# A change to a kernel

A Trainium2 kernel in raw Bass. Each change is traced through the code before it is run; then its result is given, and at the end why.

## The inputs

The reference program's inputs, by name, type and shape:

~~~text
x: float32 [32, 128, 128]
ctx_1024: float32 [32, 128, 128]
mask_BxS2_ff0: float32 [32, 128]
g_xattn: float32 [1]
g_ffn: float32 [1]
L0_xattn_wq: float32 [128, 128]
L0_xattn_bq: float32 [128]
L0_xattn_wk: float32 [128, 128]
L0_xattn_bk: float32 [128]
L0_xattn_wv: float32 [128, 128]
L0_xattn_bv: float32 [128]
L0_xattn_wo: float32 [128, 128]
L0_xattn_bo: float32 [128]
L0_ffn_gate_w: float32 [128, 8]
L0_ffn_w1: float32 [8, 128, 512]
L0_ffn_w3: float32 [8, 128, 512]
L0_ffn_w2: float32 [8, 512, 128]
~~~

## The kernel

This version passes the check below. Parts that the changes do not touch are left out, as marked.

~~~python
from contextlib import ExitStack
import numpy as np
import concourse.bass as bass
from concourse import mybir
P = 128
F32 = mybir.dt.float32
BF16 = mybir.dt.bfloat16
I32 = mybir.dt.int32
U32 = mybir.dt.uint32
ALU = mybir.AluOpType
ACT = mybir.ActivationFunctionType
AX = mybir.AxisListType
# ... lines 13 to 17 left out
def build(nc, x, ctx_in, mask_in, g_xattn, g_ffn, wq, bq, wk, bk, wv, bv, wo, bo, gate_w, w1, w3, w2, out):
    B, S, D = x.shape
    E, _, F = w1.shape
    assert S == P and D == P
    DK = D // H
    T = B * S
    GB = 4
    NG = B // GB
    GT = GB * S
    FC = F // P
    SCALE = float(1.0 / np.sqrt(DK))
# ... lines 29 to 35 left out
    assert WINDOW == QUART and 2 * GLOBAL == QUART and ROWS_K + PARTS <= WIN_AT[1] and ROWS_X <= P
# ... lines 37 to 41 left out
    NT = 2 * T // P + E - 1
    CAP = T + P
    XW = D + 2
    X_IDX, X_GATE = D, D + 1
    XE = D + E + 1
    X_MEAN = XE - 1
# ... lines 48 to 54 stand in the diff
    with ExitStack() as stack:
        def sb(name, shape, dt=F32):
            return stack.enter_context(nc.sbuf_tensor(name, shape, dt))
        def sem(name):
            return stack.enter_context(nc.semaphore(name))
# ... lines 60 to 66 left out
        stats = sb_early("stats", [P, B, 6])
        mv = sb_early("mv", [P, B, 2])
        rstd = sb_early("rstd", [P, B])
        std_x = sb_early("std_x", [P, B])
        shift = sb_early("shift", [P, B])
        cg = sb_early("cg", [P, 2, GB, D])
        xn = sb_early("xn", [P, 2, GB, D])
        xnT = sb_early("xnT", [P, 2, GT])
        ctxT = sb_early("ctxT", [P, 2, GT])
        qkf = sb_early("qkf", [P, 2, 2, GT])
        early.close()
# ... lines 78 to 84 stand in the diff
        tile_e = sb("tile_e", [P, NT], I32)
        stays = sb("stays", [P, NT])
        behind = sb("behind", [P, NT], I32)
        tile_r = sb("tile_r", [P, NT], I32)
        assert E == NG and 2 * PARTS * GT * 2 == (2 * F + FC * D) * 4
        EW = 2 * F + FC * D
        w_sb_all = sb("w_all", [P, E, EW])
        parts = w_sb_all[:].bitcast(BF16).rearrange("p g (n t) -> p g n t", t=GT)
        ident = sb("ident", [P, P])
# ... lines 94 to 102 left out
        iota_t = sb("iota_t", [P, NT])
        ones_s = sb("ones_s", [P, 2 * E])
# ... lines 105 to 110 stand in the diff
        wo_x = sb("wo_x", [P, XE])
        bo_x = sb("bo_x", [P, XE])
        gate_c = sb("gate_c", [P, E + 1])
        minus_mean = sb("minus_mean", [P, P])
        w_by_dim = {n: sb(f"w_by_dim_{n}", [P, D]) for n in ("q", "k")}
# ... lines 116 to 119 left out
        bv_row = sb("bv_row", [P, D])
        oT = sb("oT", [P, 2 * P])
        gates = sb("gates", [P, 2])
        tg = sb("tg", [P, 2])
        mrow = sb("mrow", [B, S])
# ... lines 125 to 130 stand in the diff
        rsplit = sb("rsplit", [P, 2, P // H, H])
        upper = rsplit[:].bitcast(BF16).rearrange("p u a (h w) -> p u a h w", w=2)
# ... lines 133 to 140 left out
        small_loaded = sem("small_loaded")
        WEIGHTS = 4
# ... lines 143 to 148 stand in the diff
        gates_ready = sem("gates_ready")
        xn_written = sem("xn_written")
# ... lines 151 to 157 left out
        split1 = sem("split1")
        parts_ready = sem("parts_ready")
# ... lines 160 to 186 left out
        def ctx_at(g):
# ... lines 188 to 190 left out
            return pT[:].rearrange("p h s -> p (h s)")[:, (slot - 2) * GT:(slot - 1) * GT]\
                .rearrange("p (b d) -> p b d", d=D)
# ... lines 193 to 207 left out
        def ps_qk(g, u):
            if isinstance(g, int) and g == NG - 1:
                return ps2[:, 0:2]
            return ps2[:, 2:4] if u == 0 else ps1
        def part(g, n):
            return parts[:, g, n:2 * PARTS - n:2 * PARTS - 1 - 2 * n]
        def project_sync(sp):
            x_v = x.rearrange("b s d -> s b d")
            def load_x(i):
                n = B // XCH
# ... lines 218 to 249 left out
        def window_rows(pool):
# ... lines 251 to 275 left out
            pool.affine_select(out=span, in_=span, compare_op=ALU.is_ge, fill=0.0, base=-QUART,
                               pattern=[[0, QUART]], channel_multiplier=1).then_inc(win_ready, 1)
# ... lines 278 to 283 stand in the diff
            for m in (ident, ident_b):
                pool.affine_select(out=m[:], in_=m[:], compare_op=ALU.not_equal, fill=1.0, base=0,
                                   pattern=[[-1, P]], channel_multiplier=1).then_inc(ident_ready, 1)
            window_rows(pool)
            pool.memset(minus_mean[:], -1.0 / D).then_inc(mean_ready, 1)
            pool.memset(gate_c[:, E:E + 1], -1.0 / D).then_inc(mean_ready, 1)
            pool.wait_ge(proj_loaded, 16 * PROJ)
            for n, scale in (("q", SCALE), ("k", 1.0)):
                pool.tensor_scalar(w_by_dim[n][:].rearrange("p (d h) -> p d h", h=H),
                                   w_sb[n][:].rearrange("p (h d) -> p d h", d=DK), scale, 0.0, ALU.mult, ALU.add)\
                    .then_inc(by_dim_ready, 1)
            pool.memset(va[:, :, :, DK:VW], 1.0)
# ... lines 296 to 303 left out
            def last_part(g):
                pool.wait_ge(split1, g * 2 + 2)
                pool.tensor_tensor(part(g, 2), qkf[:, g % 2], part(g, 1), ALU.subtract).then_inc(parts_ready, 1)
            pool.memset(wmask[:], 0.0).then_inc(pool_step, 1)
            pool.memset(tri[:], 1.0).then_inc(pool_step, 1)
# ... lines 309 to 314 stand in the diff
            pool.wait_ge(pool_step, 5)
            pool.memset(to_next[:, E - 1:E], -float((E - 1) * EW))
            pool.memset(to_next[:, 2 * E - 1:2 * E], 0.0)
            pool.memset(starts[:, 2 * E:2 * E + 1], float(E * CAP))
# ... lines 319 to 328 left out
            for t, pattern, base, mult in ((iota_e, [[1, E]], 0, 0), (cap_e, [[CAP, E]], 0, 0),
                                           (iota_t, [[1, NT]], 0, 0), (idx_f, [[0, 2], [S, GB]], 0, 1)):
                pool.iota(t[:], pattern, base=base, channel_multiplier=mult, allow_small_or_imprecise_dtypes=True)
            for g in range(NG - 2):
                if g == 1:
# ... lines 334 to 342 stand in the diff
                .then_inc(proj_loaded, 16)
            def std(i):
                n = B // XCH
                act.wait_ge(var_ready, i + 1)
                nc.scalar.activation(std_x[:, i * n:(i + 1) * n], mv[:, i * n:(i + 1) * n, 1], ACT.Sqrt)\
                    .then_inc(std_ready, 1)
            act.dma_start(wo_x[:, 0:D], wo).then_inc(router_loaded, 16)
            act.dma_start(bo_x[:, 0:D], bo.partition_broadcast(P)).then_inc(router_loaded, 16)
# ... lines 351 to 358 left out
            def copy_turned(g, u):
                act.wait_ge(ctx_turned, g + 1)
                nc.scalar.copy(ctxT[:, u], ps2[:, 1]).then_inc(turned_copied, 1)
                act.wait_ge(xn_turned, g + 1)
                nc.scalar.copy(xnT[:, u], ps2[:, 0]).then_inc(turned_copied, 1)
# ... lines 364 to 369 left out
            def normalise(g, u):
                act.wait_ge(shift_ready, g // 2 + 1)
                if g >= 2:
                    act.wait_ge(xn_turned, g - 1)
                for j in range(GB):
                    b = g * GB + j
                    nc.scalar.activation(xn[:, u, j], xs[:, b], ACT.Identity, bias=shift[:, b:b + 1],
                                         scale=rstd[:, b:b + 1]).then_inc(xn_written, 1)
            normalise(0, 0)
            normalise(1, 1)
# ... lines 380 to 383 left out
            nc.scalar.copy(gate_c[:, 0:E], psy[:, 0:E]).then_inc(router_ready, 1)
            nc.scalar.copy(oT[:], psy[:, P:3 * P]).then_inc(router_ready, 1)
            copy_turned(1, 1)
            normalise(2, 0)
# ... lines 388 to 392 left out
            normalise(3, 1)
# ... lines 394 to 396 left out
            normalise(4, 0)
# ... lines 398 to 400 left out
            for g in range(3, NG - 2):
                copy_turned(g + 1, (g + 1) % 2)
                normalise(g + 2, g % 2)
# ... lines 404 to 406 left out
        def project_vector(dve):
            def statistics(i):
                n = B // XCH
# ... lines 410 to 416 left out
                nc.vector.tensor_scalar(mv[:, i * n:(i + 1) * n, 1], mv[:, i * n:(i + 1) * n, 1], EPS, None,
                                        ALU.add).then_inc(var_ready, 1)
            def invert(i):
                n = B // XCH
# ... lines 421 to 436 left out
            def bias_v(g):
                dve.wait_ge(v_done, g + 1)
                nc.vector.tensor_tensor(
# ... lines 440 to 442 left out
                    ALU.add).then_inc(v_copied, 1)
            def split(g, u):
# ... lines 445 to 454 left out
                nc.vector.tensor_copy(part(g, 1), qkf[:, u]).then_inc(split1, 1)
# ... lines 456 to 475 left out
        def project_tensor(pe):
            def turn(g, u, between=None):
# ... lines 478 to 489 left out
            def project(g, u):
# ... lines 491 to 496 left out
                if not (isinstance(g, int) and g == 0):
# ... lines 498 to 502 left out
            def turn_router():
                pe.wait_ge(router_loaded, 16 * ROUTER)
                pe.wait_ge(mean_ready, 2)
                nc.tensor.matmul(psy[:, 0:E], ident[:], gate_sb[:], start=True, stop=False)
                nc.tensor.matmul(psy[:, 0:E], minus_mean[:], gate_sb[:], start=False, stop=True)
                nc.tensor.transpose(psy[:, P:2 * P], wo_x[:, 0:D], ident[:])
                nc.tensor.transpose(psy[:, 2 * P:3 * P], bo_x[:, 0:D], ident[:]).then_inc(router_turned, 1)
            def project_gates(g, u):
                pe.wait_ge(router_ready, 2)
                if not (isinstance(g, int) and g == 0):
# ... lines 513 to 518 left out
            turn(0, 0, turn_router)
            turn(1, 1)
            pe.wait_ge(proj_loaded, 16 * PROJ)
            pe.wait_ge(by_dim_ready, 2)
            for g in range(NG - 2):
                project(g, g % 2)
                project_gates(g, g % 2)
                turn(g + 2, g % 2)
# ... lines 527 to 531 left out
        squares = sb("squares", [P, D])
# ... lines 533 to 543 left out
        ed = sb("ed", [P, GB])
        ed1 = sb("ed1", [P, GB])
# ... lines 546 to 567 left out
        res_done = sem("res_done")
# ... lines 569 to 572 left out
        xr_ready = sem("xr_ready")
        xr_copied = sem("xr_copied")
        choice_step = sem("choice_step")
# ... lines 576 to 581 stand in the diff
        oh_summed = sem("oh_summed")
        gates_written = sem("gates_written")
        pos_ready = sem("pos_ready")
        rows_ready = sem("rows_ready")
        scattered = [sem(f"scattered{u}") for u in range(2)]
        AHEAD = 3
        UNROLL = 2 * GB
        LOOPS = B // UNROLL - 2
# ... lines 590 to 595 left out
        class At:
            def __init__(self, it, c):
# ... lines 598 to 603 left out
                self.turn = it * (UNROLL // GB // 2) + c // GB // 2
                self.known = isinstance(it, int)
            def plus(self, n):
                return At(self.it, self.c + n)
            def exists(self):
                return not self.known or 0 <= self.b < B
            def is_past(self, n):
                return not self.known or self.b >= n
        def batches(eng, step):
            for c in range(UNROLL):
                step(At(0, c))
            with eng.Fori(1, 1 + LOOPS) as it:
                for c in range(UNROLL):
                    step(At(it, c))
            for c in range(UNROLL):
                step(At(B // UNROLL - 1, c))
        class Group:
            def __init__(self, at, less):
# ... lines 622 to 624 left out
                self.known = at.known
            def exists(self):
                return not self.known or 0 <= self.g < NG
            def is_past(self, n):
                return not self.known or self.g >= n
        def route(at, phase):
            g = Group(at, 1)
            return g if at.j == phase and g.exists() else None
        def stand_alone(eng):
            eng.sem_inc(wait_passed[eng is nc.gpsimd], 1)
        AFTER = At(B // UNROLL - 1, UNROLL)
        LAST = Group(AFTER, 1)
        LATE = 18
        COUNTED = B - 2 * GB
        BEGUN = NG - 2
        PLANNING = tuple(COUNTED + n for n in range(1, 5))
        def begin_sums(sp, groups, n):
            sp.wait_ge(res_done, groups.stop * GB)
# ... lines 643 to 645 left out
        def attend_sync(sp):
            def load_weights(e, n):
# ... lines 648 to 655 left out
                else:
                    to = w_sb_all[:, e, 2 * F:].rearrange("p (c d) -> p c d", d=D)
# ... lines 658 to 680 left out
        def attend_tensor(pe, project_group, project_gates):
# ... lines 682 to 685 left out
            def score_max(at, banks=range(NB)):
                col = at.j * S
                if at.j % 2 == 0 and 0 in banks:
                    pe.wait_ge(qk_loaded[at.u][at.j // 2], at.turn * (16 * LOADS) + 16 * LOADS)
# ... lines 690 to 698 left out
            def turn_max(at):
                pe.wait_ge(npart_ready, at.b + 1)
                if at.is_past(3) and (r := route(at.plus(-3), 2)):
                    pe.wait_ge(rank_taken, r.g + 1)
                if at.known and at.b == COUNTED + 3:
# ... lines 704 to 706 left out
                if at.is_past(4):
                    pe.wait_ge(res_done, at.b - 3)
                elif at.known and at.b == 0:
                    pe.wait_ge(router_ready, 4)
                nc.tensor.transpose(ps_np, rsplit[:, at.c % 2].rearrange("p a h -> p (a h)"), ident[:])\
# ... lines 712 to 738 left out
            def turn_values(at):
                pe.wait_ge(oT_ready, at.b + 1)
                for n in range(2):
                    ins = nc.tensor.transpose(psm[:, n * P:(n + 1) * P], oT[:, n * P:(n + 1) * P], ident[:])
                ins.then_inc(o_turned, 1)
            def turn_attn(at):
                pe.wait_ge(attn_ready, at.b + 1)
                if at.is_past(1):
                    pe.wait_ge(res_done, at.b)
                if at.plus(3).exists():
                    pe.wait_ge(npT_ready, at.b + 4)
                nc.tensor.transpose(ps_aT, attn[:].rearrange("p h d -> p (h d)"), ident[:]).then_inc(attn_turned, 1)
            def project(at, before=None):
                pe.wait_ge(attnT_ready, at.b + 1)
                if before:
                    before()
# ... lines 755 to 767 left out
                pe.wait_ge(oh_summed, groups + 1)
                nc.tensor.matmul(ps_l[:, 0:E], ones_b[:], oh_sum[:], start=True, stop=True).then_inc(counted, 1)
# ... lines 770 to 778 stand in the diff
                    pe.wait_ge(rank_taken, NG - 1)
                    pe.wait_ge(res_done, B)
                    ranks(LAST)
                elif t == 9:
                    pe.wait_ge(rank_taken, NG)
                    count(NG)
            def step(at):
                last, ahead = at.plus(-1), at.plus(AHEAD)
                if at.exists():
                    score(at)
                if at.is_past(1) and last.exists():
                    turn_values(last)
                if ahead.exists():
# ... lines 792 to 797 stand in the diff
                    score_max(ahead, range(2, 3))
                if at.is_past(1) and last.exists():
                    turn_attn(last)
# ... lines 801 to 804 left out
                if at.is_past(1) and last.exists():
                    if (r := route(at, 2)):
                        project(last, lambda: ranks(r))
                    elif at.known and at.b == COUNTED:
                        project(last, lambda: count(EARLY))
                    else:
                        project(last)
# ... lines 812 to 828 left out
            return after, late
        def attend_scalar(act, first_part):
            def copy_max(at):
# ... lines 832 to 834 left out
                nc.scalar.copy(npT[:, at.c % 2], ps_np_upper[0:PARTS * H]).then_inc(npT_ready, 1)
# ... lines 836 to 846 left out
            def copy_values(at):
                act.wait_ge(pv_done, at.b + 1)
                nc.scalar.copy(oT[:], psm[:, 0:2 * P]).then_inc(oT_ready, 1)
            def copy_attn(at):
                act.wait_ge(attn_turned, at.b + 1)
                nc.scalar.copy(attnT[:], ps_aT).then_inc(attnT_ready, 1)
            def norm_rows(r, half):
                act.wait_ge(r_pool, r.g * 3 + 3)
                for j in range(half * (GB // 2), (half + 1) * (GB // 2)):
                    nc.scalar.activation(xr[:, r.u, 0, j, 0:D], xs[:, r.g * GB + j], ACT.Identity,
                                         bias=shift2[:, j:j + 1], scale=rstd2[:, j:j + 1]).then_inc(xr_ready, 1)
            def copy_choice(r):
                act.wait_ge(xr_ready, (r.g + 1) * GB)
                nc.scalar.copy(xr[:, r.u, 1, :, 0:D], xr[:, r.u, 0, :, 0:D]).then_inc(xr_copied, 1)
            def square(at):
                if at.is_past(1):
                    act.wait_ge(squared, at.b)
                act.wait_ge(res_done, at.b + 1)
                nc.scalar.activation(squares[:], xs[:, at.b], ACT.Square, bias=xs_all[:, at.b, X_MEAN:XE],
                                     accum_out=var2[:, at.u, at.j:at.j + 1]).then_inc(squared, 1)
            def odds(r):
                act.wait_ge(gap_ready, r.g + 1)
                nc.scalar.activation(ed[:], ed[:], ACT.Exp).then_inc(odds_ready, 1)
            def step(at):
                last, ahead = at.plus(-1), at.plus(AHEAD)
                if at.is_past(1) and last.exists():
                    copy_values(last)
# ... lines 874 to 876 left out
                if (r := route(at, 3)):
                    odds(r)
# ... lines 879 to 884 stand in the diff
                    norm_rows(r, 0)
                if (r := route(at, 3)):
                    norm_rows(r, 1)
                    copy_choice(r)
                if at.is_past(2):
# ... lines 890 to 908 stand in the diff
            nc.scalar.copy(wo_x[:, D:XE], psy[:, 0:E + 1]).then_inc(router_ready, 1)
            nc.scalar.copy(bo_x[:, D:XE], psy[:, P:P + E + 1]).then_inc(router_ready, 1)
# ... lines 911 to 914 left out
            return after, late
        def attend_vector(dve, bias_v, split, take_gates):
# ... lines 917 to 924 left out
            def residual(at):
# ... lines 926 to 928 left out
                nc.vector.scalar_tensor_tensor(out=xs_all[:, at.b], in0=ps_y, scalar=tg[:, 0:1], in1=xs_all[:, at.b],
                                               op0=ALU.mult, op1=ALU.add).then_inc(res_done, 1)
# ... lines 931 to 942 left out
            def normalise(at):
                dve.wait_ge(o_turned, at.b + 1)
                nc.vector.reciprocal(rden[:], ps_on[:, :, DK]).then_inc(rden_ready, 1)
                dve.wait_ge(rden_ready, at.b + 1)
                nc.vector.tensor_tensor(attn[:], ps_on[:, :, 0:DK], rden[:].unsqueeze(2).to_broadcast([P, H, DK]),
                                        ALU.mult).then_inc(attn_ready, 1)
            gbe = [P, GB, E]
            kgbe = [P, 2, GB, E]
            def choose(r, part):
                before = r.g * (2 * GB + 3)
                if part == 0:
                    nc.vector.tensor_copy(lg[:], xs_all[:, bass.ds(r.g * GB, GB), D:D + E]).then_inc(choice_step, 1)
                    dve.wait_ge(choice_step, before + 1)
# ... lines 956 to 958 left out
                elif part == 1:
                    dve.wait_ge(choice_step, before + GB + 1)
# ... lines 961 to 965 left out
                    nc.vector.tensor_tensor(ed[:], top[:, :, 1], top[:, :, 0], ALU.subtract).then_inc(choice_step, 1)
                else:
                    dve.wait_ge(choice_step, before + 2 * GB + 2)
# ... lines 969 to 971 left out
                    dve.wait_ge(choice_step, before + 2 * GB + 3)
                    nc.vector.tensor_tensor(ohb[:], oh[:, 0], oh[:, 1], ALU.add).then_inc(oh_ready, 1)
            def scale_gap(r):
                dve.wait_ge(r_pool, r.g * 3 + 2)
                nc.vector.tensor_tensor(ed[:], ed[:], rstd2[:], ALU.mult).then_inc(gap_ready, 1)
            def take_ranks(r):
                dve.wait_ge(ranked, r.g + 1)
                nc.vector.tensor_tensor(rank[:], ps_l.rearrange("p (b e) -> p b e", e=E),
                                        cap_e[:].unsqueeze(1).to_broadcast(gbe), ALU.add).then_inc(rank_taken, 1)
                dve.wait_ge(rank_taken, r.g + 1)
            def places(r, part):
                if part == 0:
                    nc.vector.tensor_tensor(tmp[:], oh[:], rank[:].unsqueeze(1).to_broadcast(kgbe), ALU.mult)
                    nc.vector.tensor_reduce(new_oh[:], ohb[:].rearrange("p b e -> p e b"), AX.X, ALU.add)\
                        .then_inc(place_step, 1)
                elif part == 1:
                    dve.wait_ge(place_step, r.g * 4 + 1)
                    nc.vector.tensor_reduce(posf[:], tmp[:], AX.X, ALU.add).then_inc(place_step, 1)
                    nc.vector.tensor_tensor(oh_sum[:], oh_sum[:], new_oh[:], ALU.add).then_inc(oh_summed, 1)
                else:
                    dve.wait_ge(odds_ready, r.g + 1)
                    nc.vector.tensor_scalar(ed1[:], ed[:], 1.0, None, ALU.add).then_inc(place_step, 1)
                    dve.wait_ge(place_step, r.g * 4 + 3)
                    nc.vector.reciprocal(ed1[:], ed1[:]).then_inc(place_step, 1)
            def step(at):
# ... lines 997 to 1010 stand in the diff
                    if part == 2:
                        split_max(ahead if ahead.exists() else None, out)
                        if (r := route(at, 2)):
                            take_ranks(r)
                            scale_gap(r)
                        if at.known and at.b == COUNTED:
                            dve.wait_ge(counted, 1)
                            nc.vector.tensor_copy(cnt[:], ps_l[:, 0:E]).then_inc(count_taken, 1)
                    if chosen:
                        choose(chosen, part)
                    if placed:
                        places(placed, part)
                if at.known and at.b in PLANNING:
                    plan_sure(dve, PLANNING.index(at.b))
            def after(part):
                if part == 0:
                    normalise(AFTER.plus(-1))
                else:
                    residual(AFTER.plus(-1))
            def late(t):
                if 2 <= t <= 4:
                    choose(LAST, t - 2)
                elif t == 6:
# ... lines 1034 to 1040 stand in the diff
            split(NG - 2, 0)
            bias_v(NG - 2)
            take_gates(NG - 2)
# ... lines 1044 to 1054 left out
            return after, late
        def attend_gpsimd(pool, last_part):
            def add_bias(g):
                rows = xs_all[:, bass.ds(g * GB, GB)]
                pool.tensor_tensor(rows, rows, bo_x[:].unsqueeze(1).to_broadcast([P, GB, XE]), ALU.add)\
                    .then_inc(bias_added, 1)
            def copy_v(at):
# ... lines 1062 to 1064 left out
                pool.tensor_copy(vst[:, at.c % 2].rearrange("p i (s w) -> p (i s) w", w=VS)[:, :, 0:VW],
                                 va[:, at.b]).then_inc(vst_ready, 1)
            def route_std(r):
                pool.wait_ge(squared, (r.g + 1) * GB)
                stand_alone(pool)
                pool.tensor_scalar(rstd2[:], var2[:, r.u], 1.0 / D, EPS, ALU.mult, ALU.add).then_inc(r_pool, 1)
                pool.wait_ge(r_pool, r.g * 3 + 1)
                pool.tensor_tensor(rstd2[:], rstd2[:], minus_half[:], ALU.pow).then_inc(r_pool, 1)
# ... lines 1073 to 1075 left out
            def route_tokens(r):
                pool.tensor_copy(xr_u[:, r.u, :, :, X_IDX], idx_f[:]).then_inc(rows_ready, 1)
                pool.wait_ge(rows_ready, r.g * 2 + 1)
                stand_alone(pool)
# ... lines 1080 to 1087 stand in the diff
                    .then_inc(gates_written, 1)
                pool.wait_ge(gates_written, r.g * 2 + 1)
                stand_alone(pool)
                pool.tensor_tensor(xr[:, r.u, 1, :, X_GATE], xr[:, r.u, 0, :, X_GATE], ed[:], ALU.mult)\
                    .then_inc(gates_written, 1)
            def scatter(r, rows):
# ... lines 1094 to 1098 left out
                for n in rows:
                    j, k = n // 2, n % 2
                    pool.indirect_dma_start(
                        out=rows_d, out_offset=bass.IndirectOffsetOnAxis(ap=pos[:, r.u, k, j:j + 1], axis=0),
                        in_=xr[:, r.u, k, j], in_offset=None).then_inc(scattered[r.u], 16)
# ... lines 1104 to 1109 left out
            def step(at):
                sent = Group(at, 2)
                if at.plus(1).exists():
                    copy_v(at.plus(1))
                if at.known and at.b + 1 < NG:
                    add_bias(at.b + 1)
                if (r := route(at, 2)):
                    route_std(r)
                    route_tokens(r)
                if at.known and at.b == 2:
                    padding_rows()
                if sent.exists():
                    if at.j == 0:
                        place_rows(sent)
                    scatter(sent, (range(0, 2), range(2, 5), range(5, 7), range(7, 8))[at.j])
                if at.j == 3 and sent.exists() and (not at.known or sent.g + 2 < NG):
                    pool.wait_ge(scattered[sent.u], sent.half * (2 * GB * 16) + 2 * GB * 16)
# ... lines 1127 to 1133 left out
            pool.tensor_scalar(bo_x[:], bo_x[:], tg[:, 0:1], 0.0, ALU.mult, ALU.add).then_inc(pool_step, 1)
            pool.wait_ge(pool_step, 9)
            add_bias(0)
            def late(t):
                n = t - (LATE - 2 * GB)
                if t < GB:
# ... lines 1140 to 1145 stand in the diff
                place_rows(Group(AFTER, 2))
                scatter(Group(AFTER, 2), range(GB))
                route_std(LAST)
                route_tokens(LAST)
            batches(pool, step)
            return after, late
# ... lines 1152 to 1163 left out
        assert SURE < NT and (NT - SURE) * 2 * E <= GT * H // 4
# ... lines 1165 to 1175 left out
        def tiles_of(dve, rounding):
            plan_then(dve, nc.vector.tensor_scalar(cnt_f[:], cnt[:], float(rounding), None, ALU.add))
# ... lines 1178 to 1180 left out
        def run_ends(dve, n):
            plan_then(dve, nc.vector.tensor_tensor_scan(run_end[:, 0:n], ones_s[:, 0:n], runs[:, 0:n], 0.0,
                                                        ALU.mult, ALU.add))
            plan_then(dve, nc.vector.scalar_tensor_tensor(out=jump[:, 0:n], in0=runs[:, 0:n], scalar=-float(P),
                                                          in1=starts[:, 1:n + 1], op0=ALU.mult, op1=ALU.add))
            plan_then(dve, nc.vector.tensor_tensor(jump[:, 0:n], jump[:, 0:n], starts[:, 0:n], ALU.subtract))
        def place_tiles(dve, lo, hi, n, part):
            shape = [P, hi - lo, n]
            is_past, by = (t[:, 0:(hi - lo) * n].rearrange("p (t n) -> p t n", n=n) for t in (past, past_by))
            if part == 0:
# ... lines 1191 to 1194 left out
            elif part == 1:
                plan_then(dve, nc.vector.tensor_reduce(tile_ef[:, lo:hi], by, AX.X, ALU.add))
# ... lines 1197 to 1200 left out
                plan_then(dve, nc.vector.tensor_scalar(stays[:, at:hi], stays[:, at:hi], -16.0, 16.0,
                                                       ALU.mult, ALU.add))
                plan_then(dve, nc.vector.tensor_copy(behind[:, at:hi], stays[:, at:hi]))
            elif part == 2:
                plan_then(dve, nc.vector.tensor_tensor(by, is_past, jump[:, 0:n].unsqueeze(1).to_broadcast(shape),
                                                       ALU.mult))
            else:
                plan_then(dve, nc.vector.tensor_reduce(tile_f[:, lo:hi], by, AX.X, ALU.add))
                plan_then(dve, nc.vector.scalar_tensor_tensor(out=tile_f[:, lo:hi], in0=iota_t[:, lo:hi],
                                                              scalar=float(P), in1=tile_f[:, lo:hi],
                                                              op0=ALU.mult, op1=ALU.add))
                nc.vector.tensor_copy(tile_r[:, lo:hi], tile_f[:, lo:hi]).then_inc(planned, 1)
                dve.wait_ge(planned, 1 if lo == 0 else 2)
        def plan_sure(dve, part):
            if part == 0:
                dve.wait_ge(count_taken, 1)
                tiles_of(dve, 0)
            elif part == 1:
                plan_then(dve, nc.vector.tensor_copy(runs[:, 0:E], nt_f[:]))
                plan_then(dve, nc.vector.tensor_copy(starts[:, 0:E], cap_e[:]))
                plan_then(dve, nc.vector.scalar_tensor_tensor(out=starts[:, E:2 * E], in0=nt_f[:], scalar=float(P),
                                                              in1=cap_e[:], op0=ALU.mult, op1=ALU.add))
                run_ends(dve, E)
            else:
                dve.wait_ge(scored, (B - GB) * NB)
                for n in range(2 * part - 4, 2 * part - 2):
                    place_tiles(dve, 0, SURE, E, n)
        def plan_rest(dve, part):
            if part == 0:
                dve.wait_ge(counted, 2)
                plan_then(dve, nc.vector.tensor_copy(cnt[:], ps_l[:, 0:E]))
                plan_then(dve, nc.vector.tensor_tensor(end_f[:], cnt[:], cap_e[:], ALU.add))
                nc.vector.tensor_copy(end_i[:], end_f[:]).then_inc(end_ready, 1)
            elif part == 1:
                tiles_of(dve, P - 1)
            elif part == 2:
                plan_then(dve, nc.vector.tensor_tensor(runs[:, E:2 * E], nt_f[:], runs[:, 0:E], ALU.subtract))
                run_ends(dve, 2 * E)
            elif part <= 6:
                place_tiles(dve, SURE, NT, 2 * E, part - 3)
# ... lines 1241 to 1250 left out
        xg_u = xg[:].bitcast(U32)
# ... lines 1252 to 1255 left out
        xg_loaded = [sem(f"xg_loaded{u}") for u in range(RING)]
        xg_turned = sem("xg_turned")
        xgT_ready = sem("xgT_ready")
        gate_done = sem("gate_done")
        up_done = sem("up_done")
        w13_ready = sem("w13_ready")
        silu_done = sem("silu_done")
# ... lines 1263 to 1275 stand in the diff
                for c in range(lo, lo + RING):
                    step(it * RING + c, c % RING, it + c // RING)
            for t in range(lo + turns * RING, hi):
                step(t, t % RING, t // RING)
        def expert(eng, t):
# ... lines 1281 to 1287 stand in the diff
                w_sb_all[:].rearrange("p e f -> p (e f)")[:, bass.ds(expert(dve, t), 2 * F)])\
                .then_inc(w13_ready, 1)
        def experts_sync(sp):
# ... lines 1291 to 1297 stand in the diff
                sp.wait_ge(scattered[u], len(range(u, EARLY, 2)) * (2 * GB * 16))
            for t in range(RING):
                load(t, t, 0)
            begin_sums(sp, range(BEGUN, NG), 1)
            tiles(sp, load, RING, SURE)
            plan_sync(sp)
            tiles(sp, load, SURE, NT)
# ... lines 1305 to 1307 left out
        def copy_out(eng, half):
            rows = out.rearrange("b s d -> (b s) d")
            at = slice(half * (T // 2), (half + 1) * (T // 2))
# ... lines 1311 to 1322 stand in the diff
                for n, (bank, done) in enumerate(((ps_a, gate_done), (ps_b, up_done))):
                    for c in range(FC):
                        ins = nc.tensor.matmul(bank[u % 2][:, c * P:(c + 1) * P], w13[:, u % 2, n, c * P:(c + 1) * P],
                                               xgT[:], start=True, stop=True)
                    ins.then_inc(done, 1)
            def down(t, u, at):
                pe.wait_ge(hid_ready, t + 1)
                pe.wait_ge(yt_ready, t + 1)
                for c in range(FC):
                    ins = nc.tensor.matmul(ps_d, hidT[:, u % 2, c * P:(c + 1) * P],
                                           w_sb_all[:].rearrange("p e f -> p (e f)")[:, bass.ds(at + 2 * F + c * D, D)],
                                           start=(c == 0), stop=(c == FC - 1))
                ins.then_inc(down_done, 1)
            def step(t, u, turn):
# ... lines 1337 to 1358 stand in the diff
            tiles(pe, step, LATE, NT - 1)
            before, own = expert(pe, NT - 2), expert(pe, NT - 1)
# ... lines 1361 to 1393 stand in the diff
            step(NT - 1, (NT - 1) % RING, (NT - 1) // RING)
            scale_out(NT - 1, (NT - 1) % RING, (NT - 1) // RING)
            wait_sent(act)
            copy_out(act, 1)
        def experts_vector(dve, after, late):
            def gated(t, u, turn):
# ... lines 1400 to 1403 left out
            def step(t, u, turn):
                gated(t, u, turn)
                copy_weights(dve, t + 2, u)
            after(0)
            gated(0, 0, 0)
            copy_weights(dve, 2, 0)
            after(1)
            late(0)
            for t in range(1, LATE):
                step(t, t % RING, t // RING)
                late(t)
            tiles(dve, step, LATE, NT - 2)
            for t in range(NT - 2, NT):
# ... lines 1417 to 1435 stand in the diff
            pool.wait_ge(sum_begun[1], 16 * (NG - BEGUN))
            for t in range(LATE):
                send(t, t % RING, t // RING)
                late(t)
            pool.wait_ge(planned, 2)
            tiles(pool, send, LATE, NT)
            wait_sent(pool)
        with nc.Block() as block:
# ... lines 1444 to 1449 left out
            def _(pe):
                last_groups = project_tensor(pe)
                after, late = attend_tensor(pe, *last_groups)
                experts_tensor(pe, after, late)
            @block.scalar
            def _(act):
                last_groups = project_scalar(act)
                after, late = attend_scalar(act, last_groups)
                experts_scalar(act, after, late)
            @block.vector
            def _(dve):
                last_groups = project_vector(dve)
                after, late = attend_vector(dve, *last_groups)
                experts_vector(dve, after, late)
            @block.gpsimd
            def _(pool):
                last_groups = project_gpsimd(pool)
                after, late = attend_gpsimd(pool, last_groups)
                experts_gpsimd(pool, after, late)
# ... lines 1469 to 1471 left out
def kernel(**inputs):
# ... lines 1473 to 1476 left out
    for name in _INS:
        a = np.ascontiguousarray(inputs[name])
# ... lines 1479 to 1485 left out
~~~

## The check

Each version is built for the chip and then run in the instruction-level simulator with its race detector on. The run must end, and the outputs must be finite and agree with the reference within bounds. A version can fail by a data race, a semaphore race, a deadlock, NaN or inf, wrong values, a read of memory that it has not written, or a refusal by the build. The simulator fills memory that was never written with NaN and refuses most reads of bytes that still belong to an earlier tile.

## Change 1, to the kernel above

~~~diff
--- before.py
+++ after.py
@@ -48,7 +48,7 @@
     EARLY = NG - 3
     SURE = -((E * (P - 1) - 2 * EARLY * GT) // P)
     RING = 12
-    YRING = 4
+    SENDS = 4
     mask_d = nc.dram_tensor("mask_parts_scratch", (PARTS, T), BF16, kind="Internal").ap()
     rows_d = nc.dram_tensor("expert_rows_scratch", (E * CAP + E * P, XW), F32, kind="Internal").ap()
     z_d = nc.dram_tensor("sums_scratch", (T + 2 * E * P, D), F32, kind="Internal").ap()
@@ -78,7 +78,6 @@
         fill = sb("fill", [P, 2 * E, XW])
         xr = sb("xr", [P, 2, 2, GB, XW])
         xg = sb("xg", [P, RING, XW])
-        yt = sb("yt", [P, YRING, D])
         xgT = sb("xgT", [P, P])
         tile_f = sb("tile_f", [P, NT])
         tile_ef = sb("tile_ef", [P, NT])
@@ -105,6 +104,9 @@
         to_next = sb("to_next", [P, 2 * E])
         starts = sb("starts", [P, 2 * E + 1])
         minus_half = sb("minus_half", [P, GB])
+        euler = sb("euler", [P, GB])
+        minus_one = sb("minus_one", [P, GB])
+        warm = sb("warm", [P, 2])
         xs_all = sb("xs", [P, B, XE])
         xs = xs_all[:, :, 0:D]
         w_sb = {n: sb(f"w_{n}", [P, D]) for n in ("q", "k", "v")}
@@ -125,6 +127,7 @@
         mres = sb("mres", [B, S])
         mpart = sb("mpart", [B, PARTS, S], BF16)
         va = sb("va", [P, B, H, VW])
+        yt = va[:].rearrange("p b h w -> p (b h w)")[:, 0:RING * D].rearrange("p (u d) -> p u d", d=D)
         qs = [sb(f"qs{u}", [P, H, GT], BF16) for u in range(2)]
         ks = [sb(f"ks{u}", [P, H, GT], BF16) for u in range(2)]
         pT = sb("pT", [P, H, S])
@@ -143,6 +146,7 @@
         w_loaded = [sem(f"w_loaded{u}") for u in range(WEIGHTS)]
         ctx_loaded = [sem(f"ctx_loaded{g}") for g in range(NG)]
         ident_ready = sem("ident_ready")
+        warm_ready = sem("warm_ready")
         pool_step = sem("pool_step")
         var_ready = sem("var_ready")
         std_ready = sem("std_ready")
@@ -278,6 +282,7 @@
             for n, value in enumerate((1.0, -1.0)):
                 pool.memset(signs[:, n], value).then_inc(win_ready, 1)
         def project_gpsimd(pool):
+            pool.memset(warm[:, 0:1], 1.0).then_inc(warm_ready, 1)
             pool.memset(ident[:], 0.0).then_inc(pool_step, 1)
             pool.memset(ident_b[:], 0.0).then_inc(pool_step, 1)
             pool.wait_ge(pool_step, 2)
@@ -309,6 +314,8 @@
             pool.memset(ones_b[:], 1.0)
             pool.memset(ones_s[:], 1.0)
             pool.memset(minus_half[:], -0.5)
+            pool.memset(euler[:], float(np.e))
+            pool.memset(minus_one[:], -1.0)
             pool.memset(to_next[:], float(EW)).then_inc(pool_step, 1)
             pool.memset(rsplit[:], 0.0)
             pool.memset(oh_sum[:], 0.0)
@@ -334,9 +341,13 @@
                     pool.memset(vst[:], 0.0).then_inc(vst_zeroed, 1)
                 last_part(g)
             return last_part
+        def load_table(act, function):
+            act.wait_ge(warm_ready, 1)
+            nc.scalar.activation(warm[:, 1:2], warm[:, 0:1], function)
         def project_scalar(act):
             for n, src in (("q", wq), ("k", wk), ("v", wv)):
                 act.dma_start(w_sb[n][:], src).then_inc(proj_loaded, 16)
+            load_table(act, ACT.Sqrt)
             act.dma_start(bq_col[:], bq.rearrange("(h d a) -> d h a", d=DK, a=1), allow_slow_non_contiguous=True)\
                 .then_inc(proj_loaded, 16)
             act.dma_start(bk_col[:], bk.rearrange("(h d a) -> d h a", d=DK, a=1), allow_slow_non_contiguous=True)\
@@ -576,6 +587,7 @@
         place_step = sem("place_step")
         gap_ready = sem("gap_ready")
         odds_ready = sem("odds_ready")
+        last_step = sem("last_step")
         oh_ready = sem("oh_ready")
         ranked = sem("ranked")
         rank_taken = sem("rank_taken")
@@ -770,9 +782,9 @@
             def after(part):
                 if part == 0:
                     turn_values(AFTER.plus(-1))
-                elif part == 2:
+                elif part == 1:
                     turn_attn(AFTER.plus(-1))
-                elif part == 3:
+                else:
                     project(AFTER.plus(-1))
             def late(t):
                 if t == 5:
@@ -792,6 +804,8 @@
                     score_max(ahead, range(0, 2))
                 if at.plus(2).exists():
                     turn_max(at.plus(2))
+                if at.known and at.b == B - 1:
+                    turn_rows(pe, 0, 0, 0)
                 if at.exists():
                     values(at, 0)
                 if ahead.exists():
@@ -879,6 +893,10 @@
                 if at.plus(2).exists():
                     copy_max(at.plus(2))
                     load_max(at.plus(2))
+                if at.known and at.b == B - 1:
+                    copy_rows(act, 0)
+                    copy_attn(last)
+                    return
                 if at.is_past(1) and last.exists():
                     copy_attn(last)
                 if (r := route(at, 2)):
@@ -890,19 +908,23 @@
                     square(at.plus(-2))
             def after(part):
                 if part == 0:
+                    load_table(act, ACT.Silu)
                     copy_values(AFTER.plus(-1))
-                    square(AFTER.plus(-2))
+                elif part == 1:
+                    norm_rows(route(AFTER.plus(-1), 3), 1)
+                    copy_choice(route(AFTER.plus(-1), 3))
                 else:
                     copy_attn(AFTER.plus(-1))
             def late(t):
                 if t == 1:
+                    square(AFTER.plus(-3))
+                    square(AFTER.plus(-2))
+                elif t == 2:
                     square(AFTER.plus(-1))
                 elif t in (3, 4):
                     norm_rows(LAST, t - 3)
                 elif t == 5:
                     copy_choice(LAST)
-                elif t == 7:
-                    odds(LAST)
             first_part(NG - 2, 0)
             first_part(NG - 1, 1)
             act.wait_ge(router_turned, 2)
@@ -997,14 +1019,15 @@
                 last, ahead = at.plus(-1), at.plus(AHEAD)
                 out = last if at.is_past(1) and last.exists() else None
                 chosen, placed = route(at, 1), route(at, 3)
-                if out:
-                    normalise(out)
                 if at.known and at.b == B - 1:
                     for loaded in w_loaded:
                         dve.wait_ge(loaded, 16 * 3 * E // WEIGHTS)
                     dve.wait_ge(scored, (B - GB) * NB)
-                    for t in range(2):
-                        copy_weights(dve, t, t)
+                    copy_weights(dve, 0, 0)
+                if out:
+                    normalise(out)
+                if at.known and at.b == B - 1:
+                    copy_weights(dve, 1, 1)
                 for part, banks in enumerate((range(0, 1), range(1, 3), range(3, NB))):
                     if ahead.exists():
                         take_max(ahead, banks)
@@ -1034,7 +1057,7 @@
                     take_ranks(LAST)
                     scale_gap(LAST)
                 elif t == 8:
-                    for part in range(3):
+                    for part in range(2):
                         places(LAST, part)
                 elif t >= 10:
                     plan_rest(dve, t - 10)
@@ -1080,8 +1103,16 @@
                 pool.tensor_scalar(idx_f[:], idx_f[:], float(GT), 0.0, ALU.add, ALU.add).then_inc(rows_ready, 1)
                 pool.wait_ge(rows_ready, r.g * 2 + 2)
                 stand_alone(pool)
+            def last_odds():
+                pool.wait_ge(gap_ready, NG)
+                pool.tensor_tensor(ed[:], euler[:], ed[:], ALU.pow).then_inc(last_step, 1)
+                pool.wait_ge(last_step, 1)
+                pool.tensor_scalar(ed1[:], ed[:], 1.0, 0.0, ALU.add, ALU.add).then_inc(last_step, 1)
+                pool.wait_ge(last_step, 2)
+                pool.tensor_tensor(ed1[:], ed1[:], minus_one[:], ALU.pow).then_inc(last_step, 1)
+                pool.wait_ge(last_step, 3)
             def place_rows(r):
-                pool.wait_ge(place_step, r.g * 4 + 4)
+                pool.wait_ge(place_step, r.g * 4 + (2 if r is LAST else 4))
                 stand_alone(pool)
                 pool.tensor_copy(pos[:, r.u], posf[:]).then_inc(pos_ready, 1)
                 pool.tensor_scalar(xr[:, r.u, 0, :, X_GATE], ed1[:], tg[:, 1:2], 0.0, ALU.mult, ALU.add)\
@@ -1140,6 +1171,7 @@
                     scatter(Group(AFTER, 2), (GB + t,))
                 if n >= 0:
                     if n == 0:
+                        last_odds()
                         place_rows(LAST)
                     scatter(LAST, (n,))
             def after():
@@ -1263,13 +1295,13 @@
         hid_ready = sem("hid_ready")
         down_done = sem("down_done")
         yt_ready = sem("yt_ready")
-        sent = [sem(f"sent{u}") for u in range(YRING)]
+        sent = [sem(f"sent{u}") for u in range(SENDS)]
         out_stored = sem("out_stored")
         ps_a, ps_b = (ps2[:, 0], ps2[:, 2]), (ps2[:, 1], ps2[:, 3])
         def ps_x(t):
             return ps1[:, 0, P:2 * P] if isinstance(t, int) and t < 2 else psm[:, 0:P]
         ps_d = ps1[:, 0, 0:D]
-        assert RING % YRING == 0 and YRING % 2 == 0 and NT > 2 * RING
+        assert RING % SENDS == 0 and RING % 2 == 0 and NT > 2 * RING
         def tiles(eng, step, lo, hi):
             turns = (hi - lo) // RING
             with eng.Fori(0, turns) as it:
@@ -1281,7 +1313,7 @@
             return eng.value_load(tile_e[0:1, t:t + 1] if isinstance(t, int) else tile_e[0:1, bass.ds(t, 1)],
                                   min_val=0, max_val=(E - 1) * EW)
         def sent_before(u, turn):
-            return turn * (RING // YRING) + u // YRING
+            return turn * (RING // SENDS) + u // SENDS
         def copy_weights(dve, t, u):
             nc.vector.tensor_copy(
                 w13[:, u % 2].rearrange("p n f -> p (n f)"),
@@ -1291,7 +1323,7 @@
             def load(t, u, turn):
                 row = sp.value_load(tile_r[0:1, bass.ds(t, 1)], min_val=0, max_val=E * CAP + (E - 1) * P)
                 if not (isinstance(t, int) and t < RING):
-                    sp.wait_ge(sent[u % YRING], sent_before(u, turn - 1) * 16 + 16)
+                    sp.wait_ge(sent[u % SENDS], sent_before(u, turn - 1) * 16 + 16)
                 sp.dma_start(xg[:, u], rows_d[bass.ds(row, P)]).then_inc(xg_loaded[u], 16)
             sp.wait_ge(planned, 1)
             for u in range(2):
@@ -1311,12 +1343,12 @@
             eng.dma_start(rows[at].rearrange("(p r) d -> p (r d)", p=P), z_d[at].rearrange("(p r) d -> p (r d)", p=P))\
                 .then_inc(out_stored, 16)
         def wait_sent(eng):
-            for u in range(YRING):
-                eng.wait_ge(sent[u], 16 * len(range(u, NT, YRING)))
+            for u in range(SENDS):
+                eng.wait_ge(sent[u], 16 * len(range(u, NT, SENDS)))
+        def turn_rows(pe, t, u, turn):
+            pe.wait_ge(xg_loaded[u], turn * 16 + 16)
+            nc.tensor.transpose(ps_x(t), xg[:, u, 0:D], ident[:]).then_inc(xg_turned, 1)
         def experts_tensor(pe, after, late):
-            def turn_rows(t, u, turn):
-                pe.wait_ge(xg_loaded[u], turn * 16 + 16)
-                nc.tensor.transpose(ps_x(t), xg[:, u, 0:D], ident[:]).then_inc(xg_turned, 1)
             def up(t, u):
                 pe.wait_ge(xgT_ready, t + 1)
                 pe.wait_ge(w13_ready, t + 1)
@@ -1337,22 +1369,20 @@
                 before = expert(pe, t - 1)
                 up(t, u)
                 c = u + 1
-                turn_rows(t + 1, c % RING, turn + c // RING)
+                turn_rows(pe, t + 1, c % RING, turn + c // RING)
                 down(t - 1, u - 1, before)
             for loaded in w_loaded:
                 pe.wait_ge(loaded, 16 * 3 * E // WEIGHTS)
             pe.wait_ge(planned, 1)
             pe.wait_ge(exp_done, 2 * B)
-            turn_rows(0, 0, 0)
             up(0, 0)
+            turn_rows(pe, 1, 1, 0)
             after(0)
-            turn_rows(1, 1, 0)
+            up(1, 1)
             after(1)
-            up(1, 1)
+            turn_rows(pe, 2, 2, 0)
+            down(0, 0, expert(pe, 0))
             after(2)
-            turn_rows(2, 2, 0)
-            down(0, 0, expert(pe, 0))
-            after(3)
             for t in range(2, LATE):
                 step(t, t % RING, t // RING)
                 late(t)
@@ -1361,33 +1391,36 @@
             up(NT - 1, (NT - 1) % RING)
             down(NT - 2, (NT - 2) % RING, before)
             down(NT - 1, (NT - 1) % RING, own)
+        def copy_rows(act, t):
+            act.wait_ge(xg_turned, t + 1)
+            nc.scalar.copy(xgT[:], ps_x(t)).then_inc(xgT_ready, 1)
         def experts_scalar(act, after, late):
-            def copy_rows(t):
-                act.wait_ge(xg_turned, t + 1)
-                nc.scalar.copy(xgT[:], ps_x(t)).then_inc(xgT_ready, 1)
             def gate(t, u):
                 act.wait_ge(gate_done, t + 1)
                 nc.scalar.activation(act_s[:, u % 2], ps_a[u % 2], ACT.Silu).then_inc(silu_done, 1)
             def scale_out(t, u, turn):
                 act.wait_ge(down_done, t + 1)
-                if not (isinstance(t, int) and t < YRING):
-                    act.wait_ge(sent[u % YRING], sent_before(u, turn) * 16)
-                nc.scalar.activation(yt[:, u % YRING], ps_d, ACT.Copy, scale=xg[:, u, X_GATE:X_GATE + 1])\
+                if not (isinstance(t, int) and t < RING):
+                    act.wait_ge(sent[u % SENDS], sent_before(u, turn - 1) * 16 + 16)
+                nc.scalar.activation(yt[:, u], ps_d, ACT.Copy, scale=xg[:, u, X_GATE:X_GATE + 1])\
                     .then_inc(yt_ready, 1)
             def step(t, u, turn):
                 gate(t, u)
                 if not (isinstance(t, int) and t == NT - 1):
-                    copy_rows(t + 1)
+                    copy_rows(act, t + 1)
                 if not (isinstance(t, int) and t == 0):
                     scale_out(t - 1, (u - 1) % RING, turn + (u - 1) // RING)
             act.sem_inc(yt_ready, 1)
-            copy_rows(0)
             after(0)
-            copy_rows(1)
             gate(0, 0)
+            copy_rows(act, 1)
             after(1)
-            late(0)
-            for t in range(1, LATE):
+            gate(1, 1)
+            after(2)
+            copy_rows(act, 2)
+            scale_out(0, 0, 0)
+            late(1)
+            for t in range(2, LATE):
                 step(t, t % RING, t // RING)
                 late(t)
             tiles(act, step, LATE, NT - 1)
@@ -1417,19 +1450,21 @@
                 gated(t, t % RING, 0)
         def experts_gpsimd(pool, after, late):
             def send(t, u, turn):
+                if not (isinstance(t, int) and t < SENDS):
+                    pool.wait_ge(sent[u % SENDS], sent_before(u, turn) * 16)
                 if not (isinstance(t, int) and t == 0):
                     extra = pool.value_load(behind[0:1, t:t + 1] if isinstance(t, int) else
                                             behind[0:1, bass.ds(t, 1)], min_val=0, max_val=16)
-                    for d in range(1, YRING):
+                    for d in range(1, SENDS):
                         if not (isinstance(t, int) and t < d):
-                            before = turn * (RING // YRING) + (u - d) // YRING
-                            pool.wait_ge(sent[(u - d) % YRING],
-                                         16 if isinstance(t, int) and t - d < YRING else extra + before * 16)
+                            before = turn * (RING // SENDS) + (u - d) // SENDS
+                            pool.wait_ge(sent[(u - d) % SENDS],
+                                         16 if isinstance(t, int) and t - d < SENDS else extra + before * 16)
                 pool.wait_ge(yt_ready, t + 2)
                 stand_alone(pool)
                 pool.indirect_dma_start(
                     out=z_d, out_offset=bass.IndirectOffsetOnAxis(ap=xg_u[:, u, X_IDX:X_IDX + 1], axis=0),
-                    in_=yt[:, u % YRING], in_offset=None, compute_op=ALU.add).then_inc(sent[u % YRING], 16)
+                    in_=yt[:, u], in_offset=None, compute_op=ALU.add).then_inc(sent[u % SENDS], 16)
             after()
             pool.wait_ge(planned, 1)
             pool.wait_ge(sum_begun[0], 16 * BEGUN)
~~~

### Trace

1. The diff in order.
- `YRING` becomes `SENDS`, still 4.
- `yt` (`[P, 4, D]`) leaves the allocation list between `xg` and `xgT`. It becomes a 12-slot view of `va`.
- `euler`, `minus_one`, `warm` and semaphores `warm_ready`, `last_step` are added.
- Pool memsets `warm`, `euler`, `minus_one`. ACT warms tables.
- PE `after` is renumbered. `turn_rows(pe, 0, 0, 0)` and `copy_rows(act, 0)` move into batch B-1.
- ACT returns early at B-1. Its squares, norms and choice copy move. DVE reorders `copy_weights` and `normalise`.
- The last group's odds move to Pool (`last_odds`), with `place_step` target 2.
- The send throttle moves from `scale_out` to `send`.

2. Warm-up. Pool's first line is `pool.memset(warm[:, 0:1], 1.0).then_inc(warm_ready, 1)`, and ACT waits 1 before reading column 0. Column 1 is written by ACT alone, and before its second write ACT has waited on `r_pool`, which Pool raises after waiting on ACT's `squared`. Closed.

3. Odds on Pool. Does the count of 2 hold? Part 0 of `places` increments `place_step` once at `new_oh`, and part 1 increments it once at `posf`. Only part 2 adds the other two. For LAST with g = NG-1 the count therefore ends at g*4+2. `gap_ready` rises once a group, reaching NG in DVE `late(6)`; Pool asks at its `late(10)`. The pow, add and pow chain waits on `last_step` 1, 2, 3. `ed1` was last read by Pool itself in `place_rows` of NG-2. The input to pow is a non-positive gap and the base is e, so the result is finite. This closes.

4. ACT at B-1. Here j = 3, so `route(at, 2)` is None and no first half is lost. The skipped `norm_rows(r, 1)`, `copy_choice` and `square(B-3)` reappear in `after(1)` and `late(1)`, and `odds(r)` precedes the return. Squares still run B-3, B-2, B-1, so `squared` climbs in order.

5. Could PE hang in `turn_rows(pe, 0, 0, 0)` at B-1? `xg_loaded[0]` needs `planned` 1, from `plan_sure` part 3 at batch COUNTED+4 = B-4. It also needs the scatters of groups below EARLY = NG-3, sent by batch B-5. On SP the `load` loop precedes `begin_sums(sp, range(BEGUN, NG), 1)`. No cycle appears in the printed lines.

6. `yt` over `va`. 12*128 = 1536 floats cover the first batches of `va`. The last `copy_v` read leads by `vst_ready` to the values matmuls and onward to `down(0)`, whose `down_done` ACT awaits before writing slot 0. The wait lines inside `values` are not printed, but the chain fits. Slot reuse: `scale_out(12)` has u = 0, turn = 1, and waits `sent[0]` at `sent_before(0, 0)*16+16` = 16, which is send 0. Send 4 waits 16 on `sent[0]`, send 12 waits 48. Both agree.

7. Removing `yt` also shifts addresses. The early buffers are freed by `early.close()`, and `fill`, `xr`, `xg`, `yt`, `xgT`, the tile arrays and then `w_all` are allocated over the freed space. Does `w_all` still start beyond the early end?

8. The sizes. `part` uses index pairs 0/5, 1/4, 2/3, so PARTS = 3. The assert gives 2*3*512*2 = 6144 = 12F, so F = 512 and EW = 1536. The printed code alone does not fix B; the inputs list gives B = 32. E = 8 (B = 32, NG = 8) is the natural size: a larger power of two, B = 64, needs 98304 B for `w_all` and 35072 B for `xs`, plus `va`, `qs`, `ks` and `fill`, too near or over 208 KiB. NT = 64+7 = 71, XW = 130.

9. Early bytes per partition: `stats` 768, `mv` 256, `rstd`, `std_x`, `shift` 384, then `cg`, `xn`, `xnT`, `ctxT` at 4096 each, and `qkf` 8192. Total 1408+16384+8192 = 25984.

10. Bytes before `w_all`, old: `fill` 8320, `xr` 8320, `xg` 6240, `yt` 2048, `xgT` 512, six arrays of 71 words 1704. Total 27144, which is 1160 beyond 25984. New: 27144-2048 = 25096, which is 888 short. Rounding each tensor up to 32 bytes gives 25120, still 864 short. Lines 60 to 66 are left out; permanent buffers there would move both sides equally, and further early ones would widen the overlap.

11. What meets there? The end of `qkf` is `qkf[:, 1, 1]`, about its last 220 columns. The start of `w_all` is `parts[:, 0, 0]`, about 440 bf16 columns of group 0's first q part. These are live together: group 0's first part is filled by ACT's `first_part(0, 0)`, and `split(1, 1)` then fills `qkf[:, 1]` on DVE, followed by Pool's `last_part` reading it. Group 0's parts must survive until the later load into `qs`, which `qk_loaded` counts.

12. Does a wait close it? `qkf` is paced by `split1` and `parts_ready`, which cover its own readers. Nothing printed makes `split(1, 1)` wait for group 0's parts to be loaded, and it could not. The rest of `split` is left out. Every odd group rewrites the same bytes, and later the weight loads for expert 0 land there too. Before the change the 1160 spare bytes kept these apart.

13. Weighing. The moved waits and counts close. The address shift puts live `qkf` on live `parts`: values of group 0 would be overwritten, and the accesses on DVE and the loading queue have no order. The race detector should meet this before values are compared, so a data race is forecast, with wrong values next. The doubt is lines 60 to 66.

Verdict before the run: it fails with a data race (chance of passing: 27 in 100).

### Result

The version failed with a data race.

~~~text
RaceCondition: Single-core race (core 0)
WRITE(qkf) without proper synchronization with prior op READ(w_all) that updates qk_loaded00 to 16, but this WRITE only waited on qk_loaded00 >= 0. The prior op is SDMA packets on HWDGE queue of SP (qSPDynamicHW) engines 0,1,2,3,4,5,6,7 (#27 on engine 0).
Prior Instruction I-87 :  SP DMACopy wait:S[parts_ready]>=1 out=[dt.bfloat16@qs0_set+270336:[[8192, 8], [512, 16], [1, 256]]] in=[dt.bfloat16@w_all_set:[[24576, 128], [1, 1], [1, 256]]] queue=qSPDynamicHW mode=Copy oob_is_err=True cce_op=AluOpType.bypass single_packet=False ant_dge_precooked=False  update:S[qk_loaded00]+=16
Current Instruction I-6890 : DVE TensorScalarPtr out=[dt.float32@qkf_set+1536:[[2048, 128], [1, 512]]] in=[dt.float32@ps_max_scores_set+512:[[1024, 128], [1, 512]], dt.float32@bk_col_set:[[1, 128], [1, 1]], dt.bfloat16@w_all_set+5632:[[24576, 128], [1, 512]]] op0=AluOpType.add reverse0=False op1=AluOpType.subtract reverse1=False apply_transpose=False is_tensor_scalar_addr=False is_scalar_tensor_tensor=True is_tensor_tensor_scan=False negate_second_output=False  update:S[split1]++1
~~~

## Trying a fix

Step 10 found the fault and step 11 named the meeting. SP's I-87 reads `w_all`, group 0's first part, while DVE's I-6890 writes `qkf_set+1536`, that is `qkf[:, 1, 1]`, without waiting on `qk_loaded00`. The repair must supply the room that `yt` filled before `w_all`.

~~~diff
--- before.py
+++ after.py
@@ -79,4 +79,5 @@
         xr = sb("xr", [P, 2, 2, GB, XW])
         xg = sb("xg", [P, RING, XW])
+        sb("early_room", [P, 4 * D - 32])
         xgT = sb("xgT", [P, P])
         tile_f = sb("tile_f", [P, NT])
~~~

The room is 480 words, or 1920 bytes, so `w_all` begins 128 bytes below its old place and 1032 bytes beyond the counted early end. `yt` stays a view of `va`. The three new small tensors take at most 96 padded bytes, so the total stays 32 bytes below the passing kernel's. The remaining risks are further early buffers in the left-out lines, and a fault hidden behind this one in the moved bank use or waits. Chance of passing: 77 in 100.

The patched version failed with a data race.

~~~text
RaceCondition: Single-core race (core 0)
READ(xs) without proper synchronization with prior op WRITE(xs) which is DVE instruction #573, but this READ is only synchronized with DVE instructions through #572.
Prior Instruction I-7917 : DVE TensorScalarPtr wait:S[out_done]>=32 out=[dt.float32@xs_set+4247:[[4384, 128], [1, 137]]] in=[dt.float32@ps_out_set+128:[[512, 128], [1, 137]], dt.float32@tg_set:[[2, 128], [1, 1]], dt.float32@xs_set+4247:[[4384, 128], [1, 137]]] op0=AluOpType.mult reverse0=False op1=AluOpType.add reverse1=False apply_transpose=False is_tensor_scalar_addr=False is_scalar_tensor_tensor=True is_tensor_tensor_scan=False negate_second_output=False  update:S[res_done]++1
Current Instruction I-7952 : DVE TensorCopy out=[dt.float32@lg_set:[[32, 128], [1, 32]]] in=[dt.float32@xs_set+3964:[[4384, 128], [137, 4], [1, 8]]]  update:S[choice_step]++1
~~~

### A second try, on top of the first

The first fault is gone, and another that it hid now shows. I-7917 is the last residual: 4247 = 31*137, so it writes row 31 of `xs`, raising `res_done` to 32. I-7952 is the `lg` copy of `choose(LAST, 0)`: 3964 = 28*137+128, the router columns of rows 28 to 31. Both are on DVE, and the copy's ordering stops at #572. Before the change, ACT ran `square(AFTER.plus(-1))` in `late(1)`, which waits on `res_done` 32, ahead of gate(2); `gated(2)`, likely through `silu_done` in left-out lines, passed that to DVE before its `late(2)`. The change moved this square to ACT's `late(2)`, behind gate(2), so the path is lost. The repair must supply a completion wait or an explicit drain. One on `res_done` in DVE's `late(2)` keeps ACT's new order.

~~~diff
--- before.py
+++ after.py
@@ -1054,4 +1054,6 @@
             def late(t):
                 if 2 <= t <= 4:
+                    if t == 2:
+                        dve.wait_ge(res_done, B)
                     choose(LAST, t - 2)
                 elif t == 6:
~~~

`res_done` rises once per batch and ends at B, and DVE's own `after(1)` issues the last increment before `late(2)`, so the wait orders the copy behind the residual and cannot deadlock on a later instruction. The later parts of `choose` and both parts of `places` keep their own step waits. The remaining risk is another ordering that rested on the moved squares or on `odds`, or the last group's pow on Pool. Chance of passing: 76 in 100.

The patched version passed the check.

The two runs confirm both patches in turn, though the patched version was not run on a chip: the spacer removed the first race and the wait the second. This cures both faults and gives up 1920 of the 2048 bytes freed before `w_all`. The spacer adds room and no wait, so the two buffers stay apart only while the sizes before `w_all` keep its start beyond the early end. "Both parts of `places` keep their own step waits" is false: part 0 has none; part 1 has one. The path through `silu_done` in `gated` is a guess at left-out lines.

## Why change 1 failed

The rule of the first fault comes from the message: a VectorE write must be ordered after the completion of an SP DMA's earlier read of the same bytes, by a wait of its own or by a chain of waits. Before the change the buffers did not share these bytes: by the printed allocations, 1160 spare bytes kept them apart. A chip would be exposed too: the buffers share bytes, and the Trainium skill's DMA page gives only the full increment of 16 as proof that a load is done.

The second rule, which the checker applies, is that a read of what the same engine wrote must be ordered after the write's completion. The Trainium skill's VectorE page reports stale reads between two consecutive instructions, and that a semaphore or one intervening VectorE instruction removed them. Here `copy_weights` and other VectorE work stand between the residual and the copy, so a stale read on a chip is not shown; the wait makes the order explicit. Here another engine's wait had probably supplied it.

The trace in hindsight. The forecast was right. Steps 7 to 11 decided it, and step 10's numbers recount exactly: 27144, 25096, 888, 864. The message agrees with the sizes, since 24576 bf16 per row of `w_all` over 2*1536 gives E = 8, so B = 32; and it settles a doubt: the omitted lines left the overlap in place.

Step 12 is false in "it could not": I-87's own wait is for `parts_ready` 1, none of SP's waits before it needs `split(1, 1)`, and the checker lists it as prior. Step 13 overstates "would be overwritten": the load that the message names came first in this run, so loss is possible, not shown.

Step 8's PARTS = 3 is not printed; `last_part`, which writes `part(g, 2)`, and the operand at `w_all` offset 5632 = 3072 + 5*512, group 1's index 5, support it. Its 35072 B for `xs` at B = 64 is wrong: E == NG makes E = 16 there, so XE = 145 and `xs` takes 64*145*4 = 37120 B. The conclusion stands.

Step 4 checked the order of the squares on ACT, and not whether other engines relied on their earlier place. The second run showed one that did, DVE's `choose(LAST, 0)`. Step 13's "The moved waits and counts close" was therefore false.

To carry over. When a change deletes or moves a buffer allocated over freed space, add up the bytes up to the next long-lived buffer. Compare the sum with the end of the freed ones, and check which of them are live together. When a change moves an instruction that waits, ask also which other engines got their order through that wait.
